# A change to a kernel

A Trainium2 kernel in raw Bass. Each change is traced through the code before it is run; then its result is given, and at the end why.

## The inputs

From the reference program:

~~~python
kernel_name = 'mk_perceiver_d2_seqx_r8_70a827'
~~~

The reference program's inputs, by name, type and shape:

~~~text
x: float32 [16, 32, 512]
ctx_4096: float32 [16, 512, 512]
mask_1x1xSxS2_ff0: float32 [1, 1, 32, 512]
L0_xattn_x1_scale: float32 [1]
L0_xattn_x1_zp: float32 [1]
L0_xattn_x2_scale: float32 [1]
L0_xattn_x2_zp: float32 [1]
L0_attn_scales_q: float32 [4, 4096]
L0_attn_scales_k: float32 [4, 1024]
L0_attn_scales_v: float32 [4, 1024]
L0_attn_scales_o: float32 [32, 512]
L0_attn_qw_q: int32 [512, 4096]
L0_attn_qw_k: int32 [512, 1024]
L0_attn_qw_v: int32 [512, 1024]
L0_attn_qw_o: int32 [4096, 512]
L0_ffn_weight: float32 [512, 512]
L0_ffn_bias: float32 [512]
L0_ffn_gate_w: float32 [8, 512]
L0_ffn_in_channel_scale: float32 [8, 512]
L0_ffn_out_channel_scale: float32 [8, 512]
L1_xattn_Wq: float32 [4096, 512]
L1_xattn_Wk: float32 [1024, 512]
L1_xattn_Wv: float32 [1024, 512]
L1_xattn_Wo: float32 [512, 4096]
L1_xattn_q_norm_w: float32 [128]
L1_xattn_k_norm_w: float32 [128]
L1_attn_Wq: float32 [512, 512]
L1_attn_Wk: float32 [512, 128]
L1_attn_Wv: float32 [512, 128]
L1_attn_Wo: float32 [512, 512]
L1_ffn_gate_qweight: int32 [64, 1376]
L1_ffn_gate_scales: float16 [4, 1376]
L1_ffn_gate_zeros: int32 [4, 172]
L1_ffn_up_qweight: int32 [64, 1376]
L1_ffn_up_scales: float16 [4, 1376]
L1_ffn_up_zeros: int32 [4, 172]
L1_ffn_down_qweight: int32 [172, 512]
L1_ffn_down_scales: float16 [11, 512]
L1_ffn_down_zeros: int32 [11, 64]
~~~

## The kernel

This version passes the check below. Parts that the changes do not touch are left out, as marked.

~~~python
import math
from contextlib import ExitStack
import numpy as np
import concourse.bass as bass
from concourse import mybir
ALU = mybir.AluOpType
ACT = mybir.ActivationFunctionType
AX_X = mybir.AxisListType.X
# ... lines 9 to 14 stand in the diff
TT = N // P
PB = P // S
KC = D // P
CTX = 512
CC = CTX // P
# ... lines 20 to 24 left out
NG = 3 * FB
E = 8
NH, NKV, HD = 32, 8, 128
G = NH // NKV
# ... lines 29 to 35 stand in the diff
PS = 64.0
AREA = 33984
UB = 8
PERIODS = 2 * B
NC = 4
KV_BASE = 16 * B // NC
OUT_AT = (1,4)
FILLS = 7
# ... lines 44 to 49 stand in the diff
NW = NH + 10
BIG = 32768.0
def build(nc, A, out):
    ctx = ExitStack()
    with ctx:
        def sb(name, shape, dt=F32):
            return ctx.enter_context(nc.sbuf_tensor(name, shape, dt))
        def sem(name):
            return ctx.enter_context(nc.semaphore(name))
        bank = [ctx.enter_context(nc.psum_tensor(f"bank{i}", [P, 512], F32)) for i in range(8)]
        x = sb("x", [P, TT, D])
        xn = sb("xn", [P, TT, D])
        xTh = sb("xTh", [P, KC, N], F16)
# ... lines 63 to 73 left out
        sc = sb("sc", [P, 4])
        rc = sb("rc", [P, 2])
# ... lines 76 to 81 left out
        ones16 = sb("ones16", [P, P], F16)
        ones32 = sb("ones32", [P, S])
        cosT = sb("cosT", [P, S])
        sinT = sb("sinT", [P, S])
        causal = sb("causal", [P, S])
        nrm = sb("nrm", [P, 2])
        wqk = sb("wqk", [P, 1])
# ... lines 89 to 101 stand in the diff
            f_out f_outscale f_os f_prod f_bias
             kv_high kv_low wqk_step q_high q_low q_unit q_sq q_sqh q_sql q_ss q_ln q_root q_full qh_done ql_done
            c_high c_low u_done u_high u_low ss_done r_ln r_root qb_copied sc_done sc_mul sc_max sc_nmax sc_exp
            sc_rcp sc_norm p_high p_low pt_turned ox_done ox_high ox_low
# ... lines 106 to 109 left out
        s = {n: sem(n) for n in names}
        s["c_first"] = s["const_ready"]
        s["pool_sin"] = s["const_ready"]
        ctx_loaded = [sem(f"ctx_loaded{i}") for i in range(NC)]
        raw_loaded = [sem(f"raw_loaded{i}") for i in range(6)]
        wq_loaded = [sem(f"wq_loaded{i}") for i in range(4)]
        c_loaded = sem("c_loaded")
        ow_loaded = [sem(f"ow_loaded{i}") for i in range(4)]
        kv_loaded = ctx_loaded[2:4]
        wo_loaded = wq_loaded + [sem(f"wo_loaded{i}") for i in (4, 5)]
        wo_base = [16 * NH // 4] * 4 + [0, 0]
# ... lines 121 to 127 stand in the diff
        wh = [view(KC * P, F16).rearrange("p (c n) -> p c n", c=KC) for _ in range(NU)]
        wl = [view(KC * P, F16).rearrange("p (c n) -> p c n", c=KC) for _ in range(NU)]
        rot = [view(N) for _ in range(3)]
        cosx = [view(N) for _ in range(G + 1)]
# ... lines 132 to 143 left out
        owr = [view(D, I32) for _ in range(NO)]
        ows = [view(D) for _ in range(NO)]
        owh = [view(D, F16) for _ in range(NO)]
        owl = [view(D, F16) for _ in range(NO)]
        ffn_start = taken[0]
        taken[0] = 7168
        fbias = view(D)
        fscale = view(2 * D).rearrange("p (a n) -> p a n", a=2)
        taken[0] = AREA - 8192
        raw = [view(KC * P, I32).rearrange("p (c n) -> p c n", c=KC) for _ in range(NU)]
        rsc = [view(KC * P).rearrange("p (c n) -> p c n", c=KC) for _ in range(NU)]
        taken[0] = ffn_start
        fw = view(KC * D).rearrange("p (c n) -> p c n", c=KC)
        fsg = view(KC * D, F16).rearrange("p (c n) -> p c n", c=KC)
# ... lines 158 to 163 left out
        fs16 = view(2 * D, F16).rearrange("p (a n) -> p a n", a=2)
# ... lines 165 to 170 left out
        wkh, wkl, wvh, wvl = [view(KC * NKV * HD, F16).rearrange("p (c n) -> p c n", c=KC) for _ in range(4)]
        taken[0] = 0
        Vh = view(CC * NKV * HD, F16).rearrange("p (c n) -> p c n", c=CC)
        Vl = view(CC * NKV * HD, F16).rearrange("p (c n) -> p c n", c=CC)
        PTh = view(G * CTX, F16).rearrange("p (g c r) -> p g c r", g=G, c=CC)
        PTl = view(G * CTX, F16).rearrange("p (g c r) -> p g c r", g=G, c=CC)
# ... lines 177 to 179 left out
        ch = [view(KC * CTX, F16).rearrange("p (c n) -> p c n", c=KC) for _ in range(2)]
        cl = [view(KC * CTX, F16).rearrange("p (c n) -> p c n", c=KC) for _ in range(2)]
# ... lines 182 to 192 left out
        ksq = [view(CTX) for _ in range(2)]
# ... lines 194 to 199 left out
        graw = view(512, I32)
# ... lines 201 to 216 left out
        wqh = [view(KC * HD, F16).rearrange("p (c n) -> p c n", c=KC) for _ in range(NQ)]
        wql = [view(KC * HD, F16).rearrange("p (c n) -> p c n", c=KC) for _ in range(NQ)]
        kvs = [wqr[2].rearrange("p c n -> p (c n)"), wqr[3].rearrange("p c n -> p (c n)")]
        sqf = [view(N) for _ in range(2)]
        sqh = [view(N, F16) for _ in range(2)]
        sql = [view(N, F16) for _ in range(2)]
        Rq = [view(N) for _ in range(2)]
        qf = [view(N) for _ in range(2)]
# ... lines 225 to 238 left out
        awh, awl = [view(KC * AN, F16).rearrange("p (c n) -> p c n", c=KC) for _ in range(2)]
        aoh, aol = [view(KC * D, F16).rearrange("p (c n) -> p c n", c=KC) for _ in range(2)]
# ... lines 241 to 243 left out
        aph, apl = [view(8 * P, F16).rearrange("p (j n) -> p j n", j=8) for _ in range(2)]
        assert taken[0] == 6144
        vbh, vbl = [view(PB * NKV * 68, F16).rearrange("p (b k n) -> p b k n", b=PB, k=NKV) for _ in range(2)]
        kb2h, kb2l = [view(KC * PB * 64, F16).rearrange("p (c b h s) -> p c b h s", c=KC, b=PB, h=2) for _ in range(2)]
# ... lines 248 to 256 left out
        qrot = view(D)
        kcos = view(P)
        krot = view(P)
        kx = view(D)
# ... lines 261 to 265 left out
        half_q = Qh[:].rearrange("p h b s -> p (h b s)")[:, B * D:]
# ... lines 267 to 274 left out
        ginh = [view(512, F16) for _ in range(2)]
        ginl = [view(512, F16) for _ in range(2)]
        gout = [view(512, F16) for _ in range(TT)]
# ... lines 278 to 290 left out
        EARLY_AT = [(B - 1, 0, 5), (B - 1, 0, 6), (B - 1, 1, 1), (B - 1, 1, 2), (B - 1, 1, 5), (B - 1, 1, 6)]
        def turn_at(r, t):
            return TT * 5 + TURNS.index((r, t)) + 1 if (r, t) in TURNS else TT * r + t + 1
        def norm_at(p, t):
# ... lines 295 to 306 stand in the diff
                n = g * G + u if u < G else g
                return src[u][:, bass.ds(n, 1), :], scl[u][bass.ds(n, 1), :]
            def load_block(u, g, first):
                r = u
                if not first:
                    sp.wait_ge(s["w_low"], g * NU + u - NU + 1)
                wsrc, ssrc = wblock(u, g)
                sp.dma_start(raw[r].rearrange("p c n -> p (c n)").rearrange("p (o n) -> p o n", o=1), wsrc).then_inc(raw_loaded[r], 16)
# ... lines 315 to 321 stand in the diff
            for g in range(1, NKV):
                for u in range(NU):
                    load_block(u, g, False)
            def load_ow(r, h, wait):
                if wait is not None:
                    sp.wait_ge(s["ow_low"], wait)
                sp.dma_start(owr[r].rearrange("p (o n) -> p o n", o=1), A["qw_o"][:, bass.ds(h, 1), :]).then_inc(ow_loaded[r], 16)
                sp.dma_start(ows[r].rearrange("p (o n) -> p o n", o=1), A["scales_o"][bass.ds(h, 1), :].partition_broadcast(P)).then_inc(ow_loaded[r], 16)
            def load_kv(a, W, n, wait):
                if wait is not None:
                    sp.wait_ge(s["kv_low"], wait)
                sp.dma_start(kvs[a].rearrange("p (o n) -> p o n", o=1), A[W][:, bass.ds(n, 1), :]).then_inc(kv_loaded[a], 16)
# ... lines 334 to 348 left out
            sp.dma_start(fw, A["f_weight"]).then_inc(s["f_loaded"], 16)
            sp.dma_start(fgw, A["f_gate"]).then_inc(s["f_loaded"], 16)
            for r in range(0, KR, 32):
                sp.dma_start(fscale[r:r + E, 0, :], A["f_in"]).then_inc(s["f_loaded"], 16)
                sp.dma_start(fscale[r:r + E, 1, :], A["f_outs"]).then_inc(s["f_loaded"], 16)
            sp.dma_start(fbias, A["f_bias"].partition_broadcast(P)).then_inc(s["f_loaded"], 16)
            sp.dma_start(nrm[:, 0:1], A["q_norm_w"]).then_inc(s["f_loaded"], 16)
            sp.dma_start(nrm[:, 1:2], A["k_norm_w"]).then_inc(s["f_loaded"], 16)
            def load_wq(r, h, wait):
                if wait is not None:
                    sp.wait_ge(s["q_low"], wait)
                sp.dma_start(wqr[r].rearrange("p c n -> p (c n)").rearrange("p (o n) -> p o n", o=1), A["Wq"][:, bass.ds(h, 1), :]).then_inc(wq_loaded[r], 16)
# ... lines 361 to 365 left out
            sp.wait_ge(s["x_ready"], 3 * TT)
            for g in range(G):
                sp.dma_start(maskx[g * S:(g + 1) * S, :], A["mask"]).then_inc(s["f_loaded"], 16)
            for dst, n in ((fifteen, "g_fifteen"), (shp, "g_shp"), (sh8, "g_sh8"), (gzp[0:NG, :], "g_z")):
                sp.dma_start(dst, A[n]).then_inc(s["f_loaded"], 16)
            sp.wait_ge(s["transposed"], 5 * TT)
            sp.dma_start(ctxf[:].rearrange("p c n -> p (c n)").rearrange("p (o n) -> p o n", o=1), A["ctxT"][bass.ds(0, 1)].rearrange("b p n -> p b n")).then_inc(c_loaded, 16)
# ... lines 373 to 375 left out
            def load_ctx(b):
                sp.wait_ge(s["c_low"], b)
                sp.dma_start(ctxf[:].rearrange("p c n -> p (c n)").rearrange("p (o n) -> p o n", o=1), A["ctxT"][bass.ds(b, 1)].rearrange("b p n -> p b n")).then_inc(c_loaded, 16)
# ... lines 379 to 387 left out
            def load_wo(n):
# ... lines 389 to 393 left out
                if n < NH:
                    src = A["Wo"][:, n:n + 1, :]
                elif n < NH + 6:
                    src = A["aw"][:, n - NH:n - NH + 1, :]
# ... lines 398 to 400 left out
            def load_packed(m):
                one = lambda v: v.rearrange("p (o n) -> p o n", o=1)
                if m > 0:
                    sp.wait_ge(s["w_low"], NKV * NU + 1 + m)
                    sp.dma_start(A["g_pairs"][:, m - 1:m, :], one(gpair)).then_inc(g_stored, 16)
                if m < NG:
                    sp.dma_start(one(graw), A["g_q"][:, m:m + 1, :]).then_inc(raw_loaded[0], 16)
                    sp.dma_start(one(gs16), A["g_s"][m:m + 1, :].partition_broadcast(P)).then_inc(raw_loaded[0], 16)
                    sp.dma_start(one(gz16), A["g_zrows"][m:m + 1, :].partition_broadcast(P)).then_inc(raw_loaded[0], 16)
            sp.wait_ge(s["g_zc"], 1)
            sp.dma_start(A["g_zrows"], gzc[0:NG, :]).then_inc(gz_stored, 16)
# ... lines 412 to 446 left out
            for dst, n in ((acos, "a_cos"), (asin, "a_sin"), (amask, "a_mask"), (acaus, "a_caus"), (adiag, "a_diag"), (arep.rearrange("p b n -> p (b n)"), "a_rep")):
                sp.dma_start(dst, A[n]).then_inc(s["f_loaded"], 16)
# ... lines 449 to 452 left out
            for m in range(NG):
                if m >= NR:
                    sp.wait_ge(s["g_used"], m - NR + 1)
                sp.dma_start(gring[m % NR].rearrange("p (o n) -> p o n", o=1), A["g_pairs"][:, m:m + 1, :]).then_inc(gring_loaded[m % NR], 16)
            for t in range(TT):
                sp.wait_ge(s["x_ready"], 5 * TT + t + 1)
# ... lines 459 to 483 left out
        def transpose_tile(pe, r, ready, base, step, t):
# ... lines 485 to 490 left out
            for c in range(KC):
                mm = nc.tensor.transpose(bank[t % 2][:, c * P:(c + 1) * P], xn[:, t, c * P:(c + 1) * P], ident[:])
            mm.then_inc(s["transposed"], 1)
        def transposes(pe, r, ready, base, step=1):
            for t in range(TT):
                transpose_tile(pe, r, ready, base, step, t)
# ... lines 497 to 503 left out
            nc.tensor.matmul(ps, lh, rh, start=first, stop=False)
            nc.tensor.matmul(ps, lh, rl, start=False, stop=False)
            return nc.tensor.matmul(ps, ll, rh, start=False, stop=last)
# ... lines 507 to 513 stand in the diff
                pe.wait_ge(s["ctx_coded"], b + 1)
                if t >= 2 and i == 0:
# ... lines 516 to 523 stand in the diff
            def after(g, n):
                return not isinstance(g, int) or g >= n
            def unit(u, g):
                n = g * NU + u
# ... lines 528 to 537 left out
                if u < G + 1:
                    for c in range(KC):
                        mm = split3(ps[:], wh[u][:, c, :], wl[u][:, c, :], xTh[:, c, :], xTl[:, c, :], c == 0, c == KC - 1)
                else:
                    for t in range(TT):
                        o = ps[:, t * HD:(t + 1) * HD]
                        tok = slice(t * P, (t + 1) * P)
                        for c in range(KC):
                            mm = split3(o, xTh[:, c, tok], xTl[:, c, tok], wh[u][:, c, :], wl[u][:, c, :], c == 0, c == KC - 1)
# ... lines 547 to 831 left out
            def out_project(t):
# ... lines 833 to 835 left out
                for c in range(KC):
                    mm = split3(bank[3][:], xTh[:, c, tok], xTl[:, c, tok], aoh[:, c, :], aol[:, c, :], c == 0, c == KC - 1)
# ... lines 838 to 892 left out
            def gstep(m, i, o, kind, f):
                pe.wait_ge(gring_loaded[m % NR], USED + 16 * (m // NR + 1))
                h, lo = gring[m % NR][:, 0:512], gring[m % NR][:, 512:1024]
                if kind != "down":
# ... lines 897 to 899 left out
                    for c in range(KC):
                        w = slice(c * P, (c + 1) * P)
                        mm = split3(bank[k][:], h[:, w], lo[:, w], xTh[:, c, :], xTl[:, c, :], c == 0, c == KC - 1)
# ... lines 903 to 908 left out
                        if last:
                            mm.then_inc(s["g_last"], 1)
                if m < NG - 1:
                    mm.then_inc(s["g_used"], 1)
# ... lines 913 to 919 stand in the diff
            ve.wait_ge(s["ln_aggr"], n)
            ve.tensor_scalar(vare[:, t:t + 1], mv[:, t, 1:2], EPS, 1.0, ALU.add, ALU.mult).then_inc(s["ln_var"], 1)
        def norm_out(ve, p, t):
            ve.wait_ge(s["ln_rstd"], norm_at(p, t))
            ve.tensor_scalar(xn[:, t, :], x[:, t, :], mv[:, t, 0:1], rstd[:, t:t + 1], ALU.subtract, ALU.mult).then_inc(s["ln_out"], 1)
# ... lines 925 to 933 left out
        def split_low_tile(ve, r, t):
            ve.wait_ge(s["xt_high"], TT * r + t + 1)
            tok = slice(t * P, (t + 1) * P)
            ve.tensor_tensor(xTl[:, :, tok], bview(t % 2, KC, P), xTh[:, :, tok], ALU.subtract).then_inc(s["xt_low"], 1)
# ... lines 938 to 941 left out
        def _(ve):
            ve.memset(neghalf[:], -0.5).then_inc(s["const_ready"], 1)
            ve.memset(ones16[:], 1.0).then_inc(s["const_ready"], 1)
            ve.memset(ones32[:], 1.0 / HD).then_inc(s["const_ready"], 1)
            ve.memset(onesm[:], 1.0 / HD).then_inc(s["const_ready"], 1)
            ve.memset(epst[:], EPS).then_inc(s["const_ready"], 1)
            ve.wait_ge(s["scal_loaded"], 64)
            ve.reciprocal(rc[:], sc[:, 0:2]).then_inc(s["scal_done"], 1)
            ve.tensor_scalar(zp[:], sc[:, 2:4], MID, 1.0, ALU.subtract, ALU.mult).then_inc(s["scal_done"], 1)
            ve.tensor_scalar(nz[:], sc[:, 2:4], -1.0, MID, ALU.mult, ALU.add).then_inc(s["scal_done"], 1)
            ve.tensor_tensor(s12[:], sc[:, 0:1], sc[:, 1:2], ALU.mult).then_inc(s["scal_done"], 1)
            ve.wait_ge(s["scal_done"], 4)
            ve.tensor_scalar(kz1[:], zp[:, 0:1], float(D), 0.0, ALU.mult, ALU.add).then_inc(s["scal_done"], 1)
            for t in range(TT):
                norm_stats(ve, 0, t)
            for t in range(TT):
# ... lines 958 to 971 stand in the diff
            def after(g, n):
                return not isinstance(g, int) or g >= n
            def weight(u, g):
                n = g * NU + u
                ve.wait_ge(s["w_scale"], n + 1)
                ve.scalar_tensor_tensor(out=rsc[u], in0=raw[u], scalar=8.0, in1=rsc[u], op0=ALU.subtract, op1=ALU.mult).then_inc(s["w_full"], 1)
            def tile_update(t):
                ve.wait_ge(s["ctx_used"], PB * (t + 1))
                ve.tensor_scalar(acc, bank[4 + t % 2][:], nz[:, 0:1], corr[:, t:t + 1], ALU.mult, ALU.add).then_inc(s["l0x_step"], 1)
                ve.wait_ge(s["l0x_step"], 2 * t + 1)
                ve.tensor_tensor(acc, bank[2 + t % 2][:], acc, ALU.add).then_inc(s["l0x_step"], 1)
                ve.wait_ge(s["l0x_step"], 2 * t + 2)
                ve.scalar_tensor_tensor(out=x[:, t, :], in0=acc, scalar=s12[:, 0:1], in1=x[:, t, :], op0=ALU.mult, op1=ALU.add).then_inc(s["x_ready"], 1)
                norm_stats(ve, 1, t)
                if t >= 1:
# ... lines 987 to 997 stand in the diff
                    tile_update(b // PB - 1)
            tile_update(TT - 1)
            norm_out(ve, 1, TT - 1)
            ve.wait_ge(s["const_loaded"], 48)
# ... lines 1002 to 1004 left out
            def rope(u, g):
# ... lines 1006 to 1010 left out
                ve.tensor_tensor(cosx[u].rearrange("p (b s) -> p b s", b=B), ps, tb(cosT), ALU.mult).then_inc(s["cos_done"], 1)
                if u not in POOL_SIN:
                    r = rot[u % 3].rearrange("p (b s) -> p b s", b=B)
                    ve.tensor_tensor(r, r, tb(sinT), ALU.mult).then_inc(s["sin_done"], 1)
            def rope_low(u, g):
# ... lines 1016 to 1018 left out
                if u < G:
                    ve.tensor_tensor(qgl[:, :, u, :], r3, qgh[:, :, u, :], ALU.subtract).then_inc(s["rl_done"], 1)
                else:
                    ve.tensor_tensor(kl, cosx[u], kh, ALU.subtract).then_inc(s["rl_done"], 1)
            def value_low(g):
                ve.wait_ge(s["v_high"], g + 1)
                ve.scalar_tensor_tensor(out=vl, in0=bview(unit_b[(NU - 1) % 3], TT, HD), scalar=1.0 / WS, in1=vh, op0=ALU.mult, op1=ALU.subtract).then_inc(s["v_low"], 1)
            def softmax_a(g):
# ... lines 1027 to 1029 left out
                ve.tensor_tensor(sm, bview(S_B, B, S), causal[:].rearrange("p (o s) -> p o s", o=1).to_broadcast([P, B, S]), ALU.add).then_inc(s["s_masked"], 1)
# ... lines 1031 to 1033 left out
                ve.tensor_tensor(sm, sm, smx.rearrange("p (b o) -> p b o", o=1).to_broadcast([P, B, S]), ALU.subtract).then_inc(s["s_sub"], 1)
            def softmax_b(g):
                ve.wait_ge(s["s_exp"], g + 1)
                ve.tensor_reduce(smr, sm, AX_X, ALU.add).then_inc(s["s_sum"], 1)
# ... lines 1038 to 1041 left out
            def turn_low(g):
                ve.wait_ge(s["t_high"], g + 1)
                ve.scalar_tensor_tensor(out=ptl, in0=bview(T_B, TT, P), scalar=PS, in1=pth, op0=ALU.mult, op1=ALU.subtract).then_inc(s["t_low"], 1)
            def out_low(g, i0, i1):
                for i in range(i0, i1):
# ... lines 1047 to 1050 left out
                    ve.tensor_tensor(qw, o, qv, ALU.subtract).then_inc(s["o_low"], 1)
# ... lines 1052 to 1079 left out
            def ow_full(r, ho):
                ve.wait_ge(ow_loaded[r], ho * 32 + 32)
                ve.scalar_tensor_tensor(out=ows[r], in0=owr[r], scalar=8.0, in1=ows[r], op0=ALU.subtract, op1=ALU.mult).then_inc(s["ow_full"], 1)
            def ow_low(r, ho):
                ve.wait_ge(s["ow_high"], ho * NO + r + 1)
                ve.scalar_tensor_tensor(out=owl[r], in0=ows[r], scalar=WS, in1=owh[r], op0=ALU.mult, op1=ALU.subtract).then_inc(s["ow_low"], 1)
# ... lines 1086 to 1100 left out
            def kv_low(a, lo, hi, n, ho):
                ve.wait_ge(s["kv_high"], ho * 2 + a + 1)
                blk = bass.ds(n * HD, HD)
                ve.scalar_tensor_tensor(out=lo[:, :, blk], in0=wqr[2 + a], scalar=WS, in1=hi[:, :, blk], op0=ALU.mult, op1=ALU.subtract).then_inc(s["kv_low"], 1)
# ... lines 1105 to 1118 left out
            def l0_update(t):
                ve.wait_ge(s["oproj_done"], NH - TT + t + 1)
                ve.scalar_tensor_tensor(out=x[:, t, :], in0=bank[ACC[t]][:], scalar=1.0 / (WS * PS), in1=x[:, t, :], op0=ALU.mult, op1=ALU.add).then_inc(s["x_ready"], 1)
# ... lines 1122 to 1125 left out
            ve.scalar_tensor_tensor(out=fgl, in0=fgw, scalar=WS, in1=fgh, op0=ALU.mult, op1=ALU.subtract).then_inc(s["w_low"], 1)
# ... lines 1127 to 1129 left out
            ve.scalar_tensor_tensor(out=fs16[low], in0=fscale[low], scalar=FSC, in1=fs16[low], op0=ALU.mult, op1=ALU.subtract).then_inc(s["f_fill"], 1)
            ve.wait_ge(s["f_logits"], 1)
            ve.tensor_scalar(rt, bview(2, 16, E)[:, 0:TT, :], 1.0 / WS, 0.0, ALU.mult, ALU.add).then_inc(s["f_raw"], 1)
# ... lines 1133 to 1136 left out
            ve.tensor_tensor(rt, rt, over(rmx), ALU.subtract).then_inc(s["s_sub"], 1)
            ve.wait_ge(s["s_exp"], NKV + 1)
            ve.tensor_reduce(rsm, rt, AX_X, ALU.add).then_inc(s["s_sum"], 1)
# ... lines 1140 to 1144 left out
            ve.tensor_scalar(rt16, rt, RS, 0.0, ALU.mult, ALU.add).then_inc(s["f_fill"], 1)
            ve.wait_ge(s["f_fill"], 4)
            ve.scalar_tensor_tensor(out=rt3[:, :, 32:32 + E], in0=rt, scalar=RS, in1=rt16, op0=ALU.mult, op1=ALU.subtract).then_inc(s["f_fill"], 1)
# ... lines 1148 to 1152 left out
            for t in range(TT):
                ve.wait_ge(s["f_inscale"], t + 1)
                ve.scalar_tensor_tensor(out=xn[:, t, :], in0=bank[4 + t][:], scalar=1.0 / (RS * FSC), in1=xn[:, t, :], op0=ALU.mult, op1=ALU.mult).then_inc(s["f_y"], 1)
            for t in range(2):
                ve.tensor_tensor(x[:, t, :], x[:, t, :], fbias, ALU.add).then_inc(s["f_bias"], 1)
            split_low(ve, 3)
            for t in range(2, TT):
                ve.tensor_tensor(x[:, t, :], x[:, t, :], fbias, ALU.add).then_inc(s["f_bias"], 1)
            def ffn_update(t):
# ... lines 1162 to 1166 left out
                ve.tensor_tensor(x[:, t, :], x[:, t, :], fos[t % 2], ALU.add).then_inc(s["x_ready"], 1)
# ... lines 1168 to 1171 left out
            ve.tensor_scalar(wqk[:], wqk[:], HD ** -0.5 * QS / WS, 0.0, ALU.mult, ALU.add).then_inc(s["wqk_step"], 1)
            ve.wait_ge(s["wqk_step"], 2)
            def qstep(n, r, weight, full):
                if weight:
                    r2 = (r + 2) % NQ
                    ve.wait_ge(s["q_high"], n + 3)
                    ve.scalar_tensor_tensor(out=wql[r2], in0=wqr[r2], scalar=WS, in1=wqh[r2], op0=ALU.mult, op1=ALU.subtract).then_inc(s["q_low"], 1)
# ... lines 1179 to 1190 left out
            for hq in range(1, NH // NQ - 1):
# ... lines 1192 to 1197 left out
                if hq == 5:
                    ve.wait_ge(s["g_znib"], 2)
                    ve.tensor_scalar(gzc[0:NG], gzx[0:NG], 1.0, WS, ALU.add, ALU.mult).then_inc(s["g_zc"], 1)
# ... lines 1201 to 1223 left out
            def out_low4(e, b, hh):
                ve.wait_ge(s["ox_high"], e + 1)
                hs = slice(hh * 16, hh * 16 + 16)
                ve.tensor_tensor(Ql[:, hs, bass.ds(b, 1), :].rearrange("p h o s -> p h (o s)"), bank[7][:].rearrange("p (h s) -> p h s", h=16), Qh[:, hs, bass.ds(b, 1), :].rearrange("p h o s -> p h (o s)"), ALU.subtract).then_inc(s["ox_low"], 1)
            def soft(e, i):
# ... lines 1229 to 1232 left out
                def masked(g):
                    ve.tensor_tensor_reduce(out=tmp[:, g, :], in0=tmp[:, g, :], in1=maskx, scale=1.0, scalar=-3.0e38, op0=ALU.add, op1=ALU.max, accum_out=smaxx[:, g:g + 1]).then_inc(s["sc_max"], 1)
                def negated(g):
                    ve.tensor_scalar(nmaxx[:, g:g + 1], smaxx[:, g:g + 1], -1.0, 0.0, ALU.mult, ALU.add).then_inc(s["sc_nmax"], 1)
# ... lines 1237 to 1250 left out
            def weights_of(e, i):
# ... lines 1252 to 1255 left out
                ve.tensor_scalar(rpsx[:, pair], rinvx[:, pair], PS, 0.0, ALU.mult, ALU.add).then_inc(s["sc_norm"], 1)
            def probs_low(e, i):
                for g in (2 * i, 2 * i + 1):
                    ve.wait_ge(s["p_high"], e * G + g + 1)
                    ve.scalar_tensor_tensor(out=Pl[:, g, :], in0=tmp[:, g, :], scalar=rpsx[:, g:g + 1], in1=Ph[:, g, :], op0=ALU.mult, op1=ALU.subtract).then_inc(s["p_low"], 1)
            def wo_low(n):
                ve.wait_ge(s["ow_high"], NH + n + 1)
                ve.scalar_tensor_tensor(out=wol[n], in0=wor[raw_slot(n)], scalar=WS, in1=woh[n], op0=ALU.mult, op1=ALU.subtract).then_inc(s["ow_low"], 1)
# ... lines 1264 to 1312 left out
            def xattn_update(t):
                ve.wait_ge(s["oproj_done"], NH + t + 1)
                ve.scalar_tensor_tensor(out=x[:, t, :], in0=bank[ACX[t]][:], scalar=1.0 / (WS * PS), in1=x[:, t, :], op0=ALU.mult, op1=ALU.add).then_inc(s["x_ready"], 1)
                norm_stats(ve, 4, t)
            def turned_low(r, t):
                ve.wait_ge(s["xt_high"], turn_at(r, t))
                tok = slice(t * P, (t + 1) * P)
                ve.tensor_tensor(xTl[:, :, tok], bview(TURN_B[r, t], KC, P), xTh[:, :, tok], ALU.subtract).then_inc(s["xt_low"], 1)
            def keys_rope(t):
# ... lines 1322 to 1333 left out
                ve.scalar_tensor_tensor(out=avl, in0=bank[6][:, P:2 * P], scalar=1.0 / WS, in1=avh, op0=ALU.mult, op1=ALU.subtract).then_inc(s["v_low"], 1)
            def queries_rope(t):
# ... lines 1336 to 1339 left out
                ve.tensor_tensor(xn[:, t, :].rearrange("p (h i) -> p h i", h=NH), ps.rearrange("p (h i) -> p h i", h=NH), lane(acos, NH, AH), ALU.mult).then_inc(s["ar_cos"], 1)
# ... lines 1341 to 1348 left out
            def soft_of(t):
                ve.wait_ge(s["s_done"], NKV + t + 1)
                for r in range(PB):
# ... lines 1352 to 1357 left out
                    ve.tensor_tensor(to, ps.rearrange("p (c h) s -> p c h s", c=KC), mx.rearrange("p (c h o) -> p c h o", c=KC, o=1).to_broadcast([P, KC, 2, S]), ALU.subtract).then_inc(s["s_sub"], 1)
            def turned_probs_low(t):
                for half in range(2):
                    ve.wait_ge(s["t_high"], NKV + 2 * t + half + 1)
                    ve.scalar_tensor_tensor(out=apl[:, half * 4:half * 4 + 4, :].rearrange("p j n -> p (j n)"), in0=bank[(7, 0)[half]][:], scalar=PS, in1=aph[:, half * 4:half * 4 + 4, :].rearrange("p j n -> p (j n)"), op0=ALU.mult, op1=ALU.subtract).then_inc(s["t_low"], 1)
            def outs_norm(t):
                for half in range(2):
# ... lines 1365 to 1370 left out
                    mm = ve.tensor_tensor(xn[:, t, :].rearrange("p (k a n) -> p k a n", k=4, a=2)[:, :, half, :].rearrange("p k (g d) -> p k g d", g=G), ps[:, :, 0:64].rearrange("p k (g d) -> p k g d", g=G),
                                          rv.rearrange("p k (g o) -> p k g o", o=1).to_broadcast([P, 4, G, AH]), ALU.mult)
                mm.then_inc(s["ao_full"], 1)
            def attn_update(t):
                ve.wait_ge(s["ao_proj"], t + 1)
                ve.scalar_tensor_tensor(out=x[:, t, :], in0=bank[3][:], scalar=1.0 / WS, in1=x[:, t, :], op0=ALU.mult, op1=ALU.add).then_inc(s["x_ready"], 1)
# ... lines 1377 to 1409 left out
            def gstep(m, i, o, kind, f):
# ... lines 1411 to 1427 left out
                if inner is not None:
                    ve.wait_ge(s["g_inh"], inner + 1)
                    par = 0 if isinstance(m, int) and m == 2 else parity(o)
                    ve.tensor_tensor(ginl[par], gint, ginh[par], ALU.subtract).then_inc(s["g_inl"], 1)
            blocks(ve, gstep)
            for t in range(TT):
                ve.wait_ge(s["g_half"], t + 1)
                ve.tensor_tensor(x[:, t, :], x[:, t, :], gout[t], ALU.add).then_inc(s["x_ready"], 1)
        def split_high(act, r):
            for t in range(TT):
                act.wait_ge(s["transposed"], TT * r + t + 1)
# ... lines 1439 to 1446 stand in the diff
                act.wait_ge(raw_loaded[u], g * 32 + 32)
                nc.scalar.activation(rsc[u], rsc[u], ACT.Copy, scale=WS).then_inc(s["w_scale"], 1)
            def weight_high(u, g):
                act.wait_ge(s["w_full"], g * NU + u + 1)
                if after(g, 1):
                    act.wait_ge(s["unit_done"], g * NU + u + 1 - NU)
                nc.scalar.activation(wh[u], rsc[u], ACT.Copy).then_inc(s["w_high"], 1)
            for b in range(B):
# ... lines 1455 to 1461 stand in the diff
                weight_high(u, 0)
            split_high(act, 1)
            def rotate(u, g):
                act.wait_ge(s["unit_done"], g * NU + u + 1)
# ... lines 1466 to 1480 left out
            def value_high(g):
# ... lines 1482 to 1484 left out
                nc.scalar.activation(vh, bview(unit_b[(NU - 1) % 3], TT, HD), ACT.Copy, scale=1.0 / WS).then_inc(s["v_high"], 1)
# ... lines 1486 to 1488 left out
            def turn_high(g):
# ... lines 1490 to 1492 left out
                nc.scalar.activation(pth, bview(T_B, TT, P), ACT.Copy, scale=PS).then_inc(s["t_high"], 1)
# ... lines 1494 to 1529 left out
            def ow_split(r, ho, first):
# ... lines 1531 to 1533 left out
                nc.scalar.activation(owh[r], ows[r], ACT.Copy, scale=WS).then_inc(s["ow_high"], 1)
# ... lines 1535 to 1544 left out
            def kv_split(a, ho, hi, b0):
                act.wait_ge(kv_loaded[a], ho * 16 + 16 + KV_BASE)
                nc.scalar.activation(hi[:, :, bass.ds((ho * 2 + a - b0) * HD, HD)], wqr[2 + a], ACT.Copy, scale=WS).then_inc(s["kv_high"], 1)
# ... lines 1548 to 1561 left out
            for r in range(0, KR, 32):
                nc.scalar.activation(fs16[r:r + E], fscale[r:r + E], ACT.Copy, scale=FSC).then_inc(s["f_sign"], 1)
            nc.scalar.activation(fgh, fgw, ACT.Copy, scale=WS).then_inc(s["w_high"], 1)
# ... lines 1565 to 1568 left out
            for t in range(TT):
                act.wait_ge(s["f_outscale"], t + 1)
                if t >= 2:
                    act.wait_ge(s["x_ready"], 2 * TT + t - 1)
                nc.scalar.activation(fos[t % 2], bank[2 + t % 2][:], ACT.Copy, scale=1.0 / (RS * FSC)).then_inc(s["f_os"], 1)
            split_high(act, 4)
            def qstep(n, r, weight, unit, norm):
                if weight:
# ... lines 1577 to 1580 left out
                    nc.scalar.activation(wqh[r2], wqr[r2], ACT.Copy, scale=WS).then_inc(s["q_high"], 1)
                if unit:
# ... lines 1583 to 1585 left out
                    nc.scalar.activation(sqf[r % 2], bank[r][:], ACT.Square, scale=1.0 / WS).then_inc(s["q_sq"], 1)
# ... lines 1587 to 1590 left out
                if norm:
# ... lines 1592 to 1595 left out
                    nc.scalar.activation(Rq[rp], bank[4 + rp][:], ACT.Ln, bias=epst[:, 0:1]).then_inc(s["q_ln"], 1)
                    act.wait_ge(s["q_ln"], n)
                    nc.scalar.activation(Rq[rp], Rq[rp], ACT.Exp, scale=-0.5).then_inc(s["q_root"], 1)
# ... lines 1599 to 1615 left out
            def unit_high(b, hh, u):
# ... lines 1617 to 1620 left out
                if u < G:
# ... lines 1622 to 1628 left out
                    nc.scalar.activation(ksqh[:, u, :], ps[:], ACT.Square, scale=1.0 / WS).then_inc(s["q_sqh"], 1)
                    nc.scalar.activation(ksq[u % 2], ps[:], ACT.Square, scale=1.0 / WS).then_inc(s["q_sq"], 1)
                    nc.scalar.activation(Kh[:, hh, u, :], ps[:], ACT.Copy, scale=1.0 / WS).then_inc(s["u_high"], 1)
                else:
                    if u == G and (not isinstance(b, int) or e >= 2):
                        act.wait_ge(s["ox_done"], e - 1)
                    nc.scalar.activation(Vh[:, u - G, hh * 512:hh * 512 + 512], ps[:], ACT.Copy, scale=1.0 / WS).then_inc(s["u_high"], 1)
# ... lines 1636 to 1639 left out
            def key_norm(e):
# ... lines 1641 to 1643 left out
                nc.scalar.activation(R, bank[2][:], ACT.Ln, bias=epst[:, 0:1]).then_inc(s["r_ln"], 1)
                act.wait_ge(s["r_ln"], e + 1)
                nc.scalar.activation(R, R, ACT.Exp, scale=-0.5).then_inc(s["r_root"], 1)
            def exps4(e, i):
                for g in (2 * i, 2 * i + 1):
                    act.wait_ge(s["sc_nmax"], e * G + g + 1)
                    nc.scalar.activation(tmp[:, g, :], tmp[:, g, :], ACT.Exp, bias=nmaxx[:, g:g + 1], accum_out=sumx[:, g:g + 1]).then_inc(s["sc_exp"], 1)
            def probs_high(e, i):
# ... lines 1652 to 1654 left out
                for g in (2 * i, 2 * i + 1):
                    nc.scalar.activation(Ph[:, g, :], tmp[:, g, :], ACT.Copy, scale=rpsx[:, g:g + 1]).then_inc(s["p_high"], 1)
# ... lines 1657 to 1663 left out
            def wo_high(n):
                act.wait_ge(wo_loaded[raw_slot(n)], wo_base[raw_slot(n)] + 16 * raw_uses(n))
                nc.scalar.activation(woh[n], wor[raw_slot(n)], ACT.Copy, scale=WS).then_inc(s["ow_high"], 1)
# ... lines 1667 to 1791 left out
        def _(pool):
# ... lines 1793 to 1898 left out
def tables():
# ... lines 1900 to 1906 left out
    causal = np.where(np.arange(S)[None, :] <= q[:, None], 0.0, -1e30).astype(np.float32)
# ... lines 1908 to 1928 left out
def kernel(**inputs):
# ... lines 1930 to 1935 left out
    for n in ("q", "k", "v"):
        named["qw_" + n] = column_blocks(inputs["L0_attn_qw_" + n])
        sc = np.asarray(inputs["L0_attn_scales_" + n])
# ... lines 1939 to 1978 left out
    arrays, A = {}, {}
    for n, a in named.items():
        a = np.ascontiguousarray(a)
        arrays["in_" + n] = a
        A[n] = nc.dram_tensor("in_" + n, a.shape, mybir.dt.from_np(a.dtype), kind="ExternalInput").ap()
    A["g_pairs"] = nc.dram_tensor("g_pairs", (P, NG, 1024), F16, kind="Internal").ap()
    A["g_zrows"] = nc.dram_tensor("g_zrows", (NG, 512), F16, kind="Internal").ap()
# ... lines 1986 to 1989 left out
~~~

## The check

Each version is built for the chip and then run in the instruction-level simulator with its race detector on. The run must end, and the outputs must be finite and agree with the reference within bounds. A version can fail by a data race, a semaphore race, a deadlock, NaN or inf, wrong values, a read of memory that it has not written, or a refusal by the build. The simulator fills memory that was never written with NaN and refuses most reads of bytes that still belong to an earlier tile.

## Change 1, to the kernel above

~~~diff
--- before.py
+++ after.py
@@ -9,6 +9,7 @@
 F32 = mybir.dt.float32
 F16 = mybir.dt.float16
 I32 = mybir.dt.int32
+U8 = mybir.dt.uint8
 P = 128
 B, S, D = 16, 32, 512
 N = B * S
@@ -29,7 +30,6 @@
 AN = D + 2 * NKV * AH
 HALF = HD // 2
 EPS = 1e-5
-ROUND = 1.5 * 2.0 ** 23
 MID = 128.0
 WS = 64.0
 QS = 64.0
@@ -44,6 +44,9 @@
 CONSTS = 5
 POOL_SIN = (1, 3)
 LEAD = 3
+NCU = 8
+NCQ = 4
+FIRST = 4
 NR = 6
 NA = 10
 EARLY = 6
@@ -89,13 +92,13 @@
         area = sb("area", [P, AREA], F32)
         taken = [0]
         def view(size, dt=F32):
-            words = size if dt in (F32, I32) else size // 2
+            words = size if dt in (F32, I32) else size // 4 if dt == U8 else size // 2
             v = area[:, taken[0]:taken[0] + words]
             taken[0] += words
             return v if dt == F32 else v.bitcast(dt)
         names = """x_loaded scal_loaded const_loaded ident_zero ident_ready const_ready
             scal_done ln_stats ln_aggr ln_var ln_rstd ln_out xq_step transposed xt_high xt_low x_ready
-            ctx_scaled ctx_clipped ctx_coded ctx_used l0x_step
+            ctx_scaled ctx_coded ctx_used l0x_step
             w_scale w_full w_high w_low unit_done rot_done cos_done sin_done rope_done rh_done rl_done
             v_high v_low s_done s_masked s_max s_sub s_exp s_sum s_rcp s_norm t_done t_high t_low pv_done o_high o_low
             f_loaded f_sign   f_logits f_raw       f_turned f_rT f_inscale f_y
@@ -121,7 +124,9 @@
         block = ctx.enter_context(nc.Block())
         taken[0] = 8 * KC * P // 2 * 2
         cf = [view(CC * D).rearrange("p (c d) -> p c d", c=CC) for _ in range(NC)]
-        cq = [view(CC * D, F16).rearrange("p (c d) -> p c d", c=CC) for _ in range(2)]
+        cu = [view(CC * D, U8).rearrange("p (c d) -> p c d", c=CC) for _ in range(NCU)]
+        cq = [view(CC * D, F16).rearrange("p (c d) -> p c d", c=CC) for _ in range(NCQ)]
+        xu = view(TT * D, U8).rearrange("p (t d) -> p t d", t=TT)
         acc = view(D)
         taken[0] = 0
         NU = G + 2
@@ -295,12 +300,8 @@
             return TT * 4 + NORMS.index((p, t)) + 1 if p >= 4 else TT * p + t + 1
         @block.sync
         def _(sp):
-            for i, n in enumerate(["x1_scale", "x2_scale", "x1_zp", "x2_zp"]):
-                sp.dma_start(sc[:, i:i + 1], A["L0_xattn_" + n].rearrange("(a o) -> a o", a=1).partition_broadcast(P)).then_inc(s["scal_loaded"], 16)
-            sp.dma_start(x[:], A["x"].rearrange("b s d -> (b s) d").rearrange("(t p) d -> p t d", p=P)).then_inc(s["x_loaded"], 16)
-            sp.dma_start(cosT[:], A["rope_cos"]).then_inc(s["const_loaded"], 16)
-            sp.dma_start(sinT[:], A["rope_sin"]).then_inc(s["const_loaded"], 16)
-            sp.dma_start(causal[:], A["causal"]).then_inc(s["const_loaded"], 16)
+            for t in range(TT):
+                sp.dma_start(x[:, t, :], A["x"].rearrange("b s d -> (b s) d")[t * P:(t + 1) * P]).then_inc(s["x_loaded"], 16)
             def wblock(u, g):
                 src = [A["qw_q"]] * G + [A["qw_k"], A["qw_v"]]
                 scl = [A["scales_q"]] * G + [A["scales_k"], A["scales_v"]]
@@ -315,7 +316,7 @@
                 sp.dma_start(rsc[r].rearrange("p c n -> p (c n)").rearrange("p (o n) -> p o n", o=1), ssrc.partition_broadcast(P)).then_inc(raw_loaded[r], 16)
             for b in range(B):
                 if b >= NC:
-                    sp.wait_ge(s["ctx_coded"], b - NC + 1)
+                    sp.wait_ge(s["ctx_scaled"], b - NC + 1)
                 sp.dma_start(cf[b % NC], A["ctx_4096"][b].rearrange("(c p) d -> p c d", p=P)).then_inc(ctx_loaded[b % NC], 16)
                 if B - 2 * NU <= b and (b - B) % 2 == 0:
                     load_block((b - B + 2 * NU) // 2, 0, True)
@@ -507,7 +508,7 @@
         @block.tensor
         def _(pe):
             pe.wait_ge(s["ident_ready"], 1)
-            transposes(pe, 0, "xq_step", 0, 4)
+            transposes(pe, 0, "xq_step", 0, 3)
             pe.wait_ge(s["xt_high"], TT)
             for b in range(B):
                 t, i = b // PB, b % PB
@@ -516,8 +517,8 @@
                     pe.wait_ge(s["x_ready"], t - 1)
                 pa, pb = bank[2 + t % 2], bank[4 + t % 2]
                 for c in range(CC):
-                    nc.tensor.matmul(pa[S * i:S * i + S, :], xTh[:, c, b * S:(b + 1) * S], cq[b % 2][:, c, :], start=(c == 0), stop=(c == CC - 1))
-                    mm = nc.tensor.matmul(pb[S * i:S * i + S, :], ones16[:, 0:S], cq[b % 2][:, c, :], start=(c == 0), stop=(c == CC - 1))
+                    nc.tensor.matmul(pa[S * i:S * i + S, :], xTh[:, c, b * S:(b + 1) * S], cq[b % NCQ][:, c, :], start=(c == 0), stop=(c == CC - 1))
+                    mm = nc.tensor.matmul(pb[S * i:S * i + S, :], ones16[:, 0:S], cq[b % NCQ][:, c, :], start=(c == 0), stop=(c == CC - 1))
                 mm.then_inc(s["ctx_used"], 1)
             transposes(pe, 1, "ln_out", TT)
             pe.wait_ge(s["xt_low"], TT)
@@ -913,7 +914,7 @@
             blocks(pe, gstep)
         def norm_stats(ve, p, t):
             n = norm_at(p, t)
-            ve.wait_ge(s["x_ready"], n - TT) if p else ve.wait_ge(s["x_loaded"], 16)
+            ve.wait_ge(s["x_ready"], n - TT) if p else ve.wait_ge(s["x_loaded"], 16 * t + 16)
             ve.bn_stats(stats[:, t, :], x[:, t, :]).then_inc(s["ln_stats"], 1)
             ve.wait_ge(s["ln_stats"], n)
             ve.bn_aggr(mv[:, t, :], stats[:, t, :]).then_inc(s["ln_aggr"], 1)
@@ -958,14 +959,12 @@
                 norm_out(ve, 0, t)
             ve.wait_ge(s["ln_out"], TT)
             for t in range(TT):
-                ve.tensor_scalar(xn[:, t, :], xn[:, t, :], rc[:, 0:1], sc[:, 2:3], ALU.mult, ALU.add).then_inc(s["xq_step"], 1)
-                ve.wait_ge(s["xq_step"], 4 * t + 1)
-                ve.tensor_scalar(xn[:, t, :], xn[:, t, :], 255.0, 0.0, ALU.min, ALU.max).then_inc(s["xq_step"], 1)
-                ve.wait_ge(s["xq_step"], 4 * t + 2)
-                ve.tensor_scalar(xn[:, t, :], xn[:, t, :], ROUND, ROUND + MID, ALU.add, ALU.subtract).then_inc(s["xq_step"], 1)
-                ve.wait_ge(s["xq_step"], 4 * t + 3)
+                ve.tensor_scalar(xu[:, t, :], xn[:, t, :], rc[:, 0:1], sc[:, 2:3], ALU.mult, ALU.add).then_inc(s["xq_step"], 1)
+                ve.wait_ge(s["xq_step"], 3 * t + 1)
+                ve.tensor_scalar(xn[:, t, :], xu[:, t, :], MID, 1.0, ALU.subtract, ALU.mult).then_inc(s["xq_step"], 1)
+                ve.wait_ge(s["xq_step"], 3 * t + 2)
                 ve.reduce_sum(rowsum[:, t:t + 1], xn[:, t, :], AX_X).then_inc(s["xq_step"], 1)
-            ve.wait_ge(s["xq_step"], 4 * TT)
+            ve.wait_ge(s["xq_step"], 3 * TT)
             ve.wait_ge(s["scal_done"], 5)
             ve.tensor_scalar(corr[:], rowsum[:], kz1[:, 0:1], nz[:, 1:2], ALU.subtract, ALU.mult).then_inc(s["scal_done"], 1)
             ve.wait_ge(s["scal_done"], 6)
@@ -987,11 +986,9 @@
                     norm_out(ve, 1, t - 1)
             for b in range(B):
                 ve.wait_ge(s["ctx_scaled"], b + 1)
-                ve.tensor_scalar(cf[b % NC], cf[b % NC], 255.0, 0.0, ALU.min, ALU.max).then_inc(s["ctx_clipped"], 1)
-                ve.wait_ge(s["ctx_clipped"], b + 1)
-                if b >= 2:
-                    ve.wait_ge(s["ctx_used"], b - 1)
-                ve.tensor_scalar(cq[b % 2], cf[b % NC], ROUND, ROUND + MID, ALU.add, ALU.subtract).then_inc(s["ctx_coded"], 1)
+                if b >= NCQ:
+                    ve.wait_ge(s["ctx_used"], b - NCQ + 1)
+                ve.tensor_scalar(cq[b % NCQ], cu[b % NCU], MID, 1.0, ALU.subtract, ALU.mult).then_inc(s["ctx_coded"], 1)
                 if b >= B - LEAD:
                     weight(b - B + LEAD, 0)
                 if b % PB == 0 and b:
@@ -1439,8 +1436,12 @@
                 nc.scalar.activation(xTh[:, :, t * P:(t + 1) * P], bview(t % 2, KC, P), ACT.Copy).then_inc(s["xt_high"], 1)
         @block.scalar
         def _(act):
+            for i, n in enumerate(["x1_scale", "x2_scale", "x1_zp", "x2_zp"]):
+                act.dma_start(sc[:, i:i + 1], A["L0_xattn_" + n].rearrange("(a o) -> a o", a=1).partition_broadcast(P)).then_inc(s["scal_loaded"], 16)
             act.preload_act_table_set("natural_log_exp_and_others")
-            split_high(act, 0)
+            act.dma_start(cosT[:], A["rope_cos"]).then_inc(s["const_loaded"], 16)
+            act.dma_start(sinT[:], A["rope_sin"]).then_inc(s["const_loaded"], 16)
+            act.dma_start(causal[:], A["causal"]).then_inc(s["const_loaded"], 16)
             def after(g, n):
                 return not isinstance(g, int) or g >= n
             def weight_scale(u, g):
@@ -1455,7 +1456,11 @@
                 if b == 0:
                     act.wait_ge(s["scal_done"], 1)
                 act.wait_ge(ctx_loaded[b % NC], 16 * (b // NC + 1))
-                nc.scalar.activation(cf[b % NC], cf[b % NC], ACT.Identity, bias=sc[:, 3:4], scale=rc[:, 1:2]).then_inc(s["ctx_scaled"], 1)
+                if b >= NCU:
+                    act.wait_ge(s["ctx_coded"], b - NCU + 1)
+                nc.scalar.activation(cu[b % NCU], cf[b % NC], ACT.Identity, bias=sc[:, 3:4], scale=rc[:, 1:2]).then_inc(s["ctx_scaled"], 1)
+                if b == FIRST - 1:
+                    split_high(act, 0)
                 if b >= B - LEAD - 1:
                     weight_scale(b - B + LEAD + 1, 0)
             for u in range(LEAD - 1):
~~~

### Trace

1. Hunks in order.
 - `U8` added; `ROUND` removed; `NCU = 8`, `NCQ = 4`, `FIRST = 4` added.
 - `view` counts U8 as a quarter word per element. Semaphore `ctx_clipped` is dropped.
 - `area` gains `cu` (8 slots, U8), `cq` goes from 2 to 4 slots, `xu` is added, and `acc` moves up.
 - Sync queue: `sc`, `cosT`, `sinT`, `causal` loads leave; the `x` load becomes four DMAs, all on `x_loaded`.
 - The `cf` reload waits on `ctx_scaled` instead of `ctx_coded`.
 - PE: `transposes` step 3, `cq[b % NCQ]`.
 - DVE: `norm_stats` waits `x_loaded >= 16 * t + 16`; the `x` quantizer goes through `xu` with three increments per tile; the context coding reads `cu`.
 - ACT: takes the small DMAs; `split_high(act, 0)` moves after b = 3; Identity writes `cu`.

2. Space. KC = 4, P = 128, so `taken[0]` starts at 4096. `cf` takes 4 × 2048 words, to 12288. `cu` takes 8 × 2048/4 = 4096, to 16384. `cq` takes 4 × 1024, to 20480. `xu` takes 2048/4 = 512, to 20992. `acc` ends at 21504. `raw` starts at AREA − 8192 = 25792, so block loads issued at b = 4, 6, ... miss all of these. `wh` and `wl` fill 0 to 3072, below `cf`. Names that alias 14848 to 21504 come from lines partly left out. The printed RoPE writes come only after `unit_done`, which PE raises after its context matmuls. Pool's lines are left out, so nothing is claimed for them.

3. `cf` reuse. For b = 4 the sync queue waits `ctx_scaled >= 1`. ACT raises that on completing the Identity of b = 0, which is now the only reader of `cf[0]`. For b = 15 the wait is 12, the completion of b = 11, also slot 3. The in-place writes to `cf` are gone, so `ctx_scaled` covers every remaining access.

4. `cu` reuse. ACT at b = 8 waits `ctx_coded >= 1`, DVE's completed read of `cu[0]`. At b = 15 it waits 8, the read of slot 7. DVE reads `cu[b % NCU]` after `ctx_scaled >= b + 1`. Both directions are closed.

5. `cq` reuse. DVE at b = 4 waits `ctx_used >= 1`; at b = 15 it waits 12, which is the last matmul of b = 11, slot 3. PE waits `ctx_coded >= b + 1` before reading. The increment sits on the final matmul and matmuls finish in program order, so all reads of the slot are covered.

6. Could the moved `split_high(act, 0)` form a cycle? ACT scales b = 0..3 first, needing four ungated context loads and `scal_done >= 1`. DVE reaches the reciprocal once ACT's own four `sc` DMAs reach 64; ACT issued them before any wait. DVE then does norms and quantizing, without needing ACT's later work apart from `ln_rstd`, whose producer is not printed. PE transposes after `xq_step`, ACT copies, and PE passes `xt_high >= TT`. DVE may code b = 0..3 meanwhile, and stops at b = 4 for `ctx_scaled >= 5` and `ctx_used >= 1`, both of which follow. At b = 8 ACT needs only `ctx_coded >= 1`. `weight_scale(0..3)` at b = 12..15 precedes `weight(0..2)` at b = 13..15. No cycle shows in printed lines.

7. `sc` and `rc` on ACT. `scal_done >= 1` comes from the reciprocal, which DVE issues after `scal_loaded >= 64`. Four DMAs of 16 make exactly 64, so `sc[:, 3:4]` has landed too. `const_loaded` likewise is waited only at 48, the full sum. Their queue change alters neither argument.

8. Quantizer counts. Tile 0 raises `xq_step` to 1 (xu), 2 (xn), 3 (sum); the waits are 1 and 2. Tile 3 waits 10 and 11, and the end wait is 12 = 3 * TT. PE's step is 3, though its wait line is left out. The read of `xu` follows its writer by a wait, and `reduce_sum` waits for `xn`.

9. The conversion. Clip and round-to-even by `ROUND` are now left to the write into uint8 on DVE and ACT. The result agrees only if that write saturates at 0 and 255 and rounds to nearest even. The Trainium skill does not say. U8 operands in SBUF are byte aligned, hence legal by "SBUF — State Buffer". This is an open risk of wrong values, not a demonstrated fault.

10. `x_loaded`. The sync queue runs `for t in range(TT): sp.dma_start(x[:, t, :], ...).then_inc(s["x_loaded"], 16)` with no wait between the four. DVE waits `16 * t + 16`: 16, 32, 48, 64. Is 16 met only by tile 0's load? Each transfer has 128 partitions on its slowest dimension, so k = 16 engines, each posting +1 on its own. Say tile 0 has landed on 12 engines and tile 1 on 4 of those same engines: the count is 16, while tile 0's share on 4 engines is still in flight. `ve.bn_stats(stats[:, 0, :], x[:, 0, :])` then starts. "DMA: Bandwidth & Descriptors" describes exactly this: with two DMAs in flight on one semaphore the threshold for the first can pass early, and DMAs on one issuing queue do not complete in FIFO order.

11. Does another wait close it? Before `norm_stats(ve, 0, 0)` DVE waits only on `scal_loaded` and `scal_done`, neither tied to `x`. The wait for t = 1 at 32 can be filled by tiles 2 and 3 in the same way. Only t = 3, at 64, is exact. The former single DMA with a wait of 16 was exact, and the printed ring loads use a semaphore per slot (`ctx_loaded[b % NC]`, `raw_loaded[r]`), so the shared partial count is new here. The premature read of `x[:, 0, :]` is the consequence; the root is a wait that different increments can satisfy.

12. Weighing. The ring depths, the moved copy and the counts of `xq_step` hold. The uint8 rounding is unproven and would only appear in the final comparison. The `x_loaded` thresholds 16, 32 and 48 stand at the very start of the kernel with four transfers outstanding, and a race detector that checks semaphores would meet them first. The forecast is a semaphore race on `x_loaded`; the remaining doubt is whether the detector treats one queue's transfers as ordered.

Verdict before the run: it fails with a semaphore race (chance of passing: 17 in 100).

### Result

The version failed with a semaphore race.

~~~text
SemaphoreRace: DVE (I-13772) waits for semaphore $100 x_loaded >= 16, which can be met by SP (I-52) (incremented it to 16) and also by SP (I-55) (incremented it to 64): on hardware the wait may pass after either.
~~~

## Trying a fix

Steps 10 and 11 found this. The message gives SP (I-52) bringing `x_loaded` to 16 and SP (I-55) to 64, and DVE (I-13772) is the wait for 16 in `norm_stats`. The repair tried here gives each of the four loads its own count.

~~~diff
--- before.py
+++ after.py
@@ -114,4 +114,5 @@
         s["c_first"] = s["const_ready"]
         s["pool_sin"] = s["const_ready"]
+        x_loaded = [s["x_loaded"]] + [sem(f"x_loaded{i}") for i in range(1, TT)]
         ctx_loaded = [sem(f"ctx_loaded{i}") for i in range(NC)]
         raw_loaded = [sem(f"raw_loaded{i}") for i in range(6)]
@@ -302,5 +303,5 @@
         def _(sp):
             for t in range(TT):
-                sp.dma_start(x[:, t, :], A["x"].rearrange("b s d -> (b s) d")[t * P:(t + 1) * P]).then_inc(s["x_loaded"], 16)
+                sp.dma_start(x[:, t, :], A["x"].rearrange("b s d -> (b s) d")[t * P:(t + 1) * P]).then_inc(x_loaded[t], 16)
             def wblock(u, g):
                 src = [A["qw_q"]] * G + [A["qw_k"], A["qw_v"]]
@@ -915,5 +916,5 @@
         def norm_stats(ve, p, t):
             n = norm_at(p, t)
-            ve.wait_ge(s["x_ready"], n - TT) if p else ve.wait_ge(s["x_loaded"], 16 * t + 16)
+            ve.wait_ge(s["x_ready"], n - TT) if p else ve.wait_ge(x_loaded[t], 16)
             ve.bn_stats(stats[:, t, :], x[:, t, :]).then_inc(s["ln_stats"], 1)
             ve.wait_ge(s["ln_stats"], n)
~~~

Each semaphore now receives one DMA's 16 increments, so a wait for 16 can be met only by the load of its own tile. The four loads remain separate, and three semaphores are added to a total that is not fully printed. A left-out wait on `x_loaded` would now see tile 0 only. The larger doubt is the uint8 rounding and saturation of step 9, which the first fault may have hidden. The ring counts give no further fault, so a pass is likelier. Chance of passing: 83 in 100.

The patched version passed the check.

The pass confirms that one semaphore per tile removes the race, and that no second fault shows in this check; the patched version was not run on a chip. The patch cures the fault: each wait for 16 now names its own load, with no order added between the four loads. It gives up no part of the change, only three more semaphores. `x_loaded[0]` is `s["x_loaded"]` itself, so the only printed wait on it is now the one for tile 0; whether a left-out line also waits on it cannot be seen.

## Why change 1 failed

The deciding rule is in the Trainium skill's page "DMA: Bandwidth & Descriptors": DMAs in flight that share a semaphore can pass a threshold early, and completion is not FIFO per issuing engine. Before the change one DMA loaded all of `x`, and the wait for 16 was its full count. By that page a chip could be harmed too: `bn_stats` could read part of `x[:, t, :]` before it lands. Not run on a chip.

The trace in hindsight. Steps 10 and 11 decided it, with the right cause. Step 6 is false in "At b = 8 ACT needs only `ctx_coded >= 1`": it also waits for `ctx_loaded[0]` to reach 16 * (8 // 4 + 1) = 48. That load is gated by `ctx_scaled >= 5`, so no cycle follows. Step 2's order for the RoPE writes rests partly on left-out waits in `rope`, and step 6 leaves the producer of `ln_rstd` unseen. The result settles step 12's doubt for this wait: the detector does not take the increments of these loads, though issued on one queue with no wait between them, as ordered. The patched version keeps step 9's uint8 conversion and passes, so the simulator's outputs agree with the reference within bounds; the conversion's rounding on a chip stays open.

To carry over. When one load is split into several DMAs in flight, check whether any wait uses a partial count of a shared semaphore. The full total or a semaphore per transfer identifies which data has landed. A partial count does so only if every increment that it leaves out is ordered after the wait or after the increments that it counts.
